# A change to a kernel

A Trainium2 kernel in Tile. Each change is traced through the code before it is run; then its result is given, and at the end why.

## The kernel

This version passes the check below.

~~~python
from contextlib import ExitStack
import numpy as np
import concourse.bass as bass
import concourse.tile as tile
from concourse import mybir
from concourse._compat import with_exitstack
F32 = mybir.dt.float32
I32 = mybir.dt.int32
AF = mybir.ActivationFunctionType
ALU = mybir.AluOpType
AX = mybir.AxisListType
PSUM = bass.MemoryType.PSUM
DRAM = bass.MemoryType.DRAM
P = 128
C = 256
NT = C // P
H = W = 64
L = H * W
WP = W + 2
R = 8
N = R * W
NB = N // P
NC = H // R
KK = 9
HEADS = 4
NOM = 27
ENTRIES = (H + 2) * WP + 1
ES = 2 * C
T = 8
KT = T + 2
NK = KT * KT
TC = W // T
NH = 2
GROUP = 8
EPS = 1e-5
SLOTS = NC * KK
BLOCKS = SLOTS * NB
SUM_AHEAD = 6
SCALE_AHEAD = SUM_AHEAD + 2
GATHERS = 10
LEAD = SUM_AHEAD + GATHERS
STEPS = 2 * SLOTS
STEPS_AHEAD = 12
STEPS_FIRST = 7 + 1
@with_exitstack
def preact_kernel(ctx: ExitStack, tc: tile.TileContext, a: dict, out: bass.AP):
    nc = tc.nc
    x = a["x"]
    B = x.shape[0]
    const = ctx.enter_context(tc.tile_pool(name="const", bufs=1))
    dram = ctx.enter_context(tc.tile_pool(name="dram", bufs=1, space=DRAM))
    image = const.tile([P, NT, L], F32, tag="x", name="x")
    kept = [dram.tile([P, NT, L], F32, tag=f"x1{i}", name=f"x1{i}") for i in range(2)]
    sources = x.rearrange("b (t p) l -> b p t l", p=P)
    def load_chunk(b, c, queue=nc.sync):
        s = slice(c * N, (c + 1) * N)
        queue.dma_start(image[:, :, s], sources[b][:, :, s])
    def const_tile(name, shape, queue=nc.scalar):
        t = const.tile(shape, F32, tag=name, name=name)
        queue.dma_start(t, a[name])
        return t
    for c in (0, 2, 4, 6, 7):
        load_chunk(0, c)
    gp = ctx.enter_context(tc.tile_pool(name="gp", bufs=GATHERS))
    w_qkv = [gp.tile([96, 4, C], F32, tag="g", name=f"w_qkv{i}") for i in range(2)]
    for i in range(2):
        nc.scalar.dma_start(w_qkv[i], a["w_qkv"][:, 4 * i : 4 * i + 4, :])
    w_kgT = gp.tile([96, 8, KK], F32, tag="g", name="w_kgT")
    nc.scalar.dma_start(w_kgT, a["w_kgT"])
    for c in (1, 3, 5):
        load_chunk(0, c, nc.scalar)
    alpha = const_tile("alpha", [P, 1])
    gmat = const_tile("gmat", [P, P])
    bkg = const_tile("bkg", [P, 1])
    w_qkvT = const_tile("w_qkvT", [P, NT, 3 * C])
    ident = const_tile("ident", [P, P])
    near_k = const_tile("near_k", [P, NK])
    spread = const_tile("spread", [P, NK], nc.sync)
    near = const_tile("near", [NK, T * T], nc.sync)
    turn_y = const_tile("turn_y", [P, 3, KK], nc.sync)
    turn_x = const_tile("turn_x", [P, 3, 3], nc.sync)
    beta = const_tile("beta", [P, 1], nc.sync)
    w_projT = const_tile("w_projT", [P, NT, C], nc.sync)
    w_off = const_tile("w_off", [P, NT, KK, 32], nc.sync)
    b_off = const_tile("b_off", [P, 1], nc.sync)
    base = const_tile("base", [P, NC * NB, 2 * KK], nc.sync)
    eps = const.tile([P, 1], F32, tag="eps", name="eps")
    nc.vector.memset(eps, EPS)
    one = const.tile([P, 1], F32, name="one")
    nc.vector.memset(one, 1.0)
    wts2 = []
    for i in range(2):
        t = const.tile([P, NB, HEADS, 32], F32, tag=f"wts{i}", name=f"wts{i}")
        nc.vector.memset(t, 0.0)
        wts2.append(t)
    xns = [const.tile([P, NT, R + 2, WP], F32, tag=f"xn{i}", name=f"xn{i}") for i in range(3)]
    for t in xns:
        nc.gpsimd.memset(t, 0.0)
    kt = const.tile([P, NT, R + 2, WP], F32, tag="k", name="k")
    vt = const.tile([P, NT, TC, KT, KT], F32, tag="v", name="v")
    nc.gpsimd.memset(kt, 0.0)
    nc.gpsimd.memset(vt, 0.0)
    w_effT = const.tile([P, NT, P // 2], F32, tag="w_effT", name="w_effT")
    nc.vector.memset(w_effT, 0.0)
    zero = gp.tile([P, 2 * ES], F32, tag="g", name="zero")
    nc.vector.memset(zero, 0.0)
    tables = []
    for i in range(min(2, B)):
        t = dram.tile([ENTRIES, ES], F32, tag=f"table{i}", name=f"table{i}")
        tables.append(t)
        nc.sync.dma_start(t[:WP], zero[:WP, :ES])
        nc.sync.dma_start(
            t[WP - 1 : WP - 1 + H * WP].rearrange("(r x) e -> r (x e)", x=WP)[:, : 2 * ES],
            zero[:H],
        )
        for o in range(H * WP, ENTRIES, P):
            n = min(P, ENTRIES - o)
            nc.sync.dma_start(t[o : o + n], zero[:n, :ES])
    w_conv = const_tile("w_conv", [P, NT, KK, C], nc.sync)
    p1 = ctx.enter_context(tc.tile_pool(name="p1", bufs=1))
    p2 = ctx.enter_context(tc.tile_pool(name="p2", bufs=2))
    wp = ctx.enter_context(tc.tile_pool(name="wp", bufs=4))
    ps_a = ctx.enter_context(tc.tile_pool(name="ps_a", bufs=4, space=PSUM))
    ps_t = ctx.enter_context(tc.tile_pool(name="ps_t", bufs=2, space=PSUM))
    ps_o = ctx.enter_context(tc.tile_pool(name="ps_o", bufs=NT, space=PSUM))
    def psum_a(name):
        return ps_a.tile([P, 512], F32, tag="a", name=name)
    class Norm:
        def __init__(self, stats, name):
            self.name = name
            self.mv = mv = p1.tile([P, NT, 2], F32, tag="mv", name=f"mv_{name}")
            for ct in range(NT):
                nc.vector.bn_aggr(mv[:, ct, :], stats[:, ct].rearrange("p c s -> p (c s)"))
        def means(self):
            mv, name = self.mv, self.name
            ps = psum_a(f"gn_{name}")
            nc.tensor.matmul(ps[:, 0:NT], gmat, mv[:, :, 0], start=True, stop=True)
            self.gn = gn = p2.tile([P, 3, NT], F32, tag="gn", name=f"gn_{name}")
            nc.vector.tensor_copy(gn[:, 0, :], ps[:, 0:NT])
            self.d = d = p1.tile([P, NT], F32, tag="gnd", name=f"gnd_{name}")
            nc.vector.tensor_sub(d, mv[:, :, 0], gn[:, 0, :])
            nc.vector.tensor_mul(d, d, d)
            nc.vector.tensor_add(d, d, mv[:, :, 1])
        def ready(self):
            gn, name = self.gn, self.name
            ps = psum_a(f"gv_{name}")
            nc.tensor.matmul(ps[:, 0:NT], gmat, self.d, start=True, stop=True)
            std = p1.tile([P, NT], F32, tag="gns", name=f"gns_{name}")
            nc.scalar.activation(std, ps[:, 0:NT], AF.Sqrt, bias=eps)
            nc.vector.reciprocal(gn[:, 1, :], std)
            nc.vector.scalar_tensor_tensor(
                gn[:, 2, :], gn[:, 0, :], -1.0, gn[:, 1, :], ALU.mult, ALU.mult
            )
            return gn
    def folded():
        ps = psum_a("eff")[:, : NT * HEADS * KK].rearrange(
            "p (c h k) -> p c h k", c=NT, h=HEADS
        )
        for ct in range(NT):
            for h in range(HEADS):
                for i in range(2):
                    nc.tensor.matmul(
                        ps[:, ct, h, :],
                        w_qkv[h // 2][:, 2 * (h % 2) + i, ct * P : (ct + 1) * P],
                        w_kgT[:, 2 * h + i, :],
                        start=(i == 0),
                        stop=(i == 1),
                    )
        return ps
    def fold(ps):
        for ct in range(NT):
            nc.vector.tensor_scalar(
                w_effT[:, ct, 0 : HEADS * KK],
                ps[:, ct].rearrange("p h k -> p (h k)"),
                alpha,
                None,
                ALU.mult,
            )
        nc.vector.tensor_scalar(bkg, bkg, alpha, None, ALU.mult)
    def normed(xt, gn, c, at, above=None, cts=range(NT)):
        xn = xns[at]
        lo, hi = max(0, R * c - 1), min(H, R * c + R + 1)
        if above is not None:
            kept = 2 if c + 1 < NC else 1
            lo += kept
            nc.vector.tensor_scalar(
                xn[:, :, 0:kept, 1 : W + 1],
                xns[above][:, :, R : R + kept, 1 : W + 1],
                one,
                None,
                ALU.mult,
            )
        if c == 0 and 0 in cts:
            nc.vector.memset(xn[:, :, 0, :], 0.0)
        if c == NC - 1 and 0 in cts:
            nc.vector.memset(xn[:, :, R + 1, :], 0.0)
        even = lo + (hi - lo) // 2 * 2
        for a, b in [(lo, even)] + [(even, hi)] * (even < hi):
            o = a - (R * c - 1)
            for ct in cts:
                nc.vector.tensor_scalar(
                    xn[:, ct, o : o + b - a, 1 : W + 1],
                    xt[:, ct, a * W : b * W].rearrange("p (r w) -> p r w", w=W),
                    gn[:, 0, ct : ct + 1],
                    gn[:, 1, ct : ct + 1],
                    ALU.subtract,
                    ALU.mult,
                )
        return xn
    def strided(t, step, n, offset, size):
        ap = [list(d) for d in t.ap]
        return bass.AP(
            tensor=t.tensor, offset=t.offset + offset, ap=[ap[0], [step, n], *ap[1:-1], [1, size]]
        )
    def window(t, ct, k):
        dy, dx = divmod(k, 3)
        if ct is None:
            return t[:, :, dy : dy + R, dx : dx + W]
        return t[:, ct, dy : dy + R, dx : dx + W]
    stats0: dict = {}
    norm0: dict = {}
    def first_stats(b, c):
        if c == 0:
            stats0[b] = p2.tile([P, NT, NC, 6], F32, tag="stats0", name=f"stats0_{b}")
        for ct in range(NT):
            nc.vector.bn_stats(
                stats0[b][:, ct, c, :], image[:, ct, c * N : (c + 1) * N]
            )
        if c == NC - 1:
            norm0[b] = Norm(stats0[b], f"0_{b}")
    class Attention:
        G = NB * HEADS
        def __init__(self, b, c, xn, stats):
            self.c, self.u, self.xn, self.stats = c, f"{b}_{c}", xn, stats
            self.xt, self.b = image, b
        def q(self, m):
            if m == 0:
                self.qt = p1.tile([P, NT, N], F32, tag="q", name=f"q_{self.u}")
            ps = psum_a(f"psq_{self.u}_{m}")
            for ct in range(NT):
                nc.tensor.matmul(
                    ps,
                    w_qkvT[:, ct, m * P : (m + 1) * P],
                    window(self.xn, ct, 4),
                    start=(ct == 0),
                    stop=(ct == NT - 1),
                )
            nc.scalar.copy(
                self.qt[:, m].rearrange("p (t y x) -> p y t x", y=T, x=T),
                ps.rearrange("p (y t x) -> p y t x", y=T, x=T),
            )
        def carry_k(self):
            if self.c + 1 < NC:
                nc.scalar.copy(kt[:, :, 0:2, :], kt[:, :, R : R + 2, :])
        def carry_v(self):
            if self.c + 1 < NC:
                nc.scalar.copy(
                    vt[:, :, :, 0:2, :].rearrange("p c t y x -> p (c t) (y x)"),
                    vt[:, :, :, R : R + 2, :].rearrange("p c t y x -> p (c t) (y x)"),
                )
        def keyed(self, which, m, to):
            for lo, hi in [(0, 2)] * (self.c == 0) + [(2, R + 2)]:
                ps = psum_a(f"ps{'qkv'[which]}_{self.u}_{lo}_{m}")
                o = which * C + m * P
                for ct in range(NT):
                    nc.tensor.matmul(
                        ps[:, : (hi - lo) * W],
                        w_qkvT[:, ct, o : o + P],
                        self.xn[:, ct, lo:hi, 1 : W + 1],
                        start=(ct == 0),
                        stop=(ct == NT - 1),
                    )
                to(lo, hi, ps[:, : (hi - lo) * W].rearrange("p (r w) -> p r w", w=W))
        def k(self, m):
            self.keyed(
                1, m, lambda lo, hi, ps: nc.scalar.copy(kt[:, m, lo:hi, 1 : W + 1], ps)
            )
        def v(self, m):
            def to(lo, hi, ps):
                nc.scalar.copy(
                    vt[:, m, 1 : TC - 1, lo:hi, :], strided(ps, T, TC - 2, T - 1, KT)
                )
                nc.scalar.copy(
                    strided(vt[:, m, 0, lo:hi, :], (TC - 1) * NK - 1, 2, 1, KT - 1),
                    strided(ps, W - KT + 1, 2, 0, KT - 1),
                )
            self.keyed(2, m, to)
        def products(self, jj):
            if jj == 0:
                self.qk = p1.tile([P, NB, NT, 2, NK], F32, tag="qk", name=f"qk_{self.u}")
            qk = self.qk
            self.both = both = [psum_a(f"qk_{self.u}_{jj}_{h}") for h in range(2)]
            for ct in range(NT):
                for j in range(2):
                    for t in range(2):
                        o = 2 * (2 * jj + j) + t
                        for h in range(2):
                            r = slice(64 * h, 64 * h + 64)
                            n = (2 * j + ct) * NK
                            nc.tensor.matmul(
                                both[h][64 * t : 64 * t + 64, n : n + NK],
                                self.qt[r, ct, o * T * T : (o + 1) * T * T],
                                kt[r, ct, :, T * o : T * o + KT],
                                start=True,
                                stop=True,
                            )
            o = 4 * (jj + 1) * T * T
            holds[:] = [self.qt[:, NT - 1, o - 1 : o]]
        def masked(self, jj):
            for h in range(2):
                nc.vector.tensor_mul(
                    self.qk[:, 2 * jj : 2 * jj + 2, :, h, :],
                    self.both[h][:, : 4 * NK].rearrange("p (j c k) -> p j c k", j=2, c=NT),
                    near_k.unsqueeze(1).unsqueeze(1).to_broadcast([P, 2, NT, NK]),
                )
        def logits_1(self):
            G = self.G
            qk = self.qk.rearrange("p j c h (y x) -> p (j c h y) x", x=KT)
            by = p1.tile([P, G * KT, 3], F32, tag="tw", name=f"by_{self.u}")
            nc.vector.tensor_reduce(
                by, qk[:, :, 0:9].rearrange("p g (a x) -> p g x a", x=3), AX.X, ALU.add
            )
            nc.vector.tensor_add(by[:, :, 0], by[:, :, 0], qk[:, :, 9])
            self.by = by.rearrange("p (g y) x -> p g (y x)", y=KT)
        def logits_2(self):
            G, by = self.G, self.by
            self.lt = lt = p1.tile([P, G, KK], F32, tag="lt", name=f"lt_{self.u}")
            nc.vector.tensor_reduce(
                lt, by[:, :, 0:27].rearrange("p g (a k) -> p g k a", k=KK), AX.X, ALU.add
            )
            nc.vector.tensor_add(lt[:, :, 0:3], lt[:, :, 0:3], by[:, :, 27:30])
        def generated(self):
            ps = psum_a(f"gen_{self.u}")
            for ct in range(NT):
                nc.tensor.matmul(
                    ps[64 * ct : 64 * ct + 64, :],
                    w_effT[:, ct],
                    window(self.xn, ct, 4),
                    start=True,
                    stop=True,
                )
            self.gs = gs = p1.tile([P, N], F32, tag="gs", name=f"gs_{self.u}")
            nc.scalar.activation(
                gs.rearrange("p (t y x) -> p y t x", y=T, x=T),
                ps.rearrange("p (y t x) -> p y t x", y=T, x=T),
                AF.Identity,
                bias=bkg,
            )
        def turned(self):
            ps = psum_a(f"gt_{self.u}")
            for j in range(NB):
                nc.tensor.transpose(
                    ps[:, j * P : (j + 1) * P], self.gs[:, j * P : (j + 1) * P], ident
                )
            self.gt = ps
        def summed(self):
            ps, n = self.gt, HEADS * KK
            self.kb = kb = p1.tile([P, self.G, KK], F32, tag="kb", name=f"kb_{self.u}")
            nc.vector.tensor_reduce(
                kb.rearrange("p (j h) k -> p j (h k)", j=NB),
                ps.rearrange("p (j c k) -> p j k c", j=NB, c=NT)[:, :, 0:n],
                AX.X,
                ALU.add,
            )
        def softmax_1(self):
            G, u, lt = self.G, self.u, self.lt
            mx = p1.tile([P, G], F32, tag="mx", name=f"mx_{u}")
            nc.vector.tensor_reduce(mx, lt, AX.X, ALU.max)
            nc.vector.tensor_sub(lt, lt, mx.unsqueeze(2).to_broadcast([P, G, KK]))
            nc.scalar.activation(lt, lt, AF.Exp)
        def softmax_2(self):
            G, e = self.G, self.lt
            sm = p1.tile([P, G], F32, tag="sm", name=f"sm_{self.u}")
            nc.vector.tensor_reduce(sm, e, AX.X, ALU.add)
            nc.vector.reciprocal(sm, sm)
            nc.vector.tensor_mul(e, e, sm.unsqueeze(2).to_broadcast([P, G, KK]))
        def twisted(self):
            G, kb, u = self.G, self.kb, self.u
            tw = p1.tile([P, G, 3, KK], F32, tag="tw", name=f"tw_{u}")
            nc.vector.tensor_mul(
                tw,
                kb.unsqueeze(2).to_broadcast([P, G, 3, KK]),
                turn_y.unsqueeze(1).to_broadcast([P, G, 3, KK]),
            )
            nc.vector.tensor_reduce(
                kb.rearrange("p g (a x) -> p g a x", a=3),
                tw.rearrange("p g a (y x) -> p g a x y", y=3),
                AX.X,
                ALU.add,
            )
            tw = p1.tile([P, G * 3, 3, 3], F32, tag="tw", name=f"tx_{u}")
            nc.vector.tensor_mul(
                tw,
                kb.rearrange("p g (a x) -> p (g a) x", a=3)
                .unsqueeze(2)
                .to_broadcast([P, G * 3, 3, 3]),
                turn_x.unsqueeze(1).to_broadcast([P, G * 3, 3, 3]),
            )
            nc.vector.tensor_reduce(
                kb.rearrange("p g (a c) -> p (g a) c", c=3), tw, AX.X, ALU.add
            )
        def softmax_3(self):
            nc.vector.scalar_tensor_tensor(
                wts2[self.c % 2].rearrange("p j h k -> p (j h) k")[:, :, 0:KK],
                self.lt,
                beta,
                self.kb,
                ALU.mult,
                ALU.add,
            )
        def weights(self):
            ps = psum_a(f"w_{self.u}")
            for j in range(NB):
                nc.tensor.transpose(
                    ps[:, j * P : (j + 1) * P],
                    wts2[self.c % 2][:, j].rearrange("p h k -> p (h k)"),
                    ident,
                )
            self.wsb = p1.tile([P, N], F32, tag="gs", name=f"wsb_{self.u}")
            nc.scalar.copy(self.wsb, ps)
        def spread_weights(self):
            self.wk = []
            for h in range(HEADS):
                ps = psum_a(f"wk_{self.u}_{h}")
                nc.tensor.matmul(
                    ps[:NK],
                    spread[32 * h : 32 * h + KK],
                    self.wsb[32 * h : 32 * h + KK],
                    start=True,
                    stop=True,
                )
                wk = p2.tile([NK, N], F32, tag="wk", name=f"wk_{self.u}_{h}", bufs=HEADS)
                nc.vector.tensor_mul(
                    wk.rearrange("p (t n) -> p t n", n=T * T),
                    ps[:NK].rearrange("p (t n) -> p t n", n=T * T),
                    near.unsqueeze(1).to_broadcast([NK, TC, T * T]),
                )
                self.wk.append(wk)
        def keys(self, i):
            self.vk = p1.tile([NK, TC // NH, C], F32, tag="vk", name=f"vk_{self.u}_{i}")
            for j in range(TC // NH // 2):
                ps = psum_a(f"vk_{self.u}_{i}_{j}")
                for t in range(2):
                    o = TC // NH * i + 2 * j + t
                    for ct in range(NT):
                        nc.tensor.transpose(
                            ps[:NK, t * C + ct * P : t * C + (ct + 1) * P],
                            vt[:, ct, o].rearrange("p y x -> p (y x)"),
                            ident,
                        )
                nc.scalar.copy(
                    self.vk[:, 2 * j : 2 * j + 2, :].rearrange("p t c -> p (t c)"), ps[:NK]
                )
        def weighted(self, i):
            n = N // NH
            if i == 0:
                self.acc = p1.tile([P, NT, N], F32, tag="q", name=f"acc_{self.u}")
            av = psum_a(f"av_{self.u}_{i}").rearrange("p (m n) -> p m n", m=NT)
            for g in range(2):
                for t in range(TC // NH):
                    for h in range(2):
                        o = 64 * (2 * g + h)
                        nc.tensor.matmul(
                            av[64 * h : 64 * h + 64, g, t * T * T : (t + 1) * T * T],
                            self.vk[:, t, o : o + 64],
                            self.wk[2 * g + h][:, i * n + t * T * T : i * n + (t + 1) * T * T],
                            start=True,
                            stop=True,
                        )
            nc.scalar.copy(self.acc[:, :, i * n : (i + 1) * n], av)
            holds[:] = [self.vk[:, TC // NH - 1, C - 1 : C]]
        def project(self, m):
            ps = psum_a(f"proj_{self.u}_{m}")
            for ct in range(NT):
                nc.tensor.matmul(
                    ps,
                    w_projT[:, ct, m * P : (m + 1) * P],
                    self.acc[:, ct].rearrange("p (t y x) -> p y t x", y=T, x=T),
                    start=(ct == 0),
                    stop=(ct == NT - 1),
                )
            return ps
        def add(self, m, ps):
            x1 = self.xt[:, m, self.c * N : (self.c + 1) * N]
            nc.vector.tensor_add(x1, ps, x1)
        def second_stats(self):
            for ct in range(NT):
                nc.vector.bn_stats(
                    self.stats[:, ct, self.c, :],
                    self.xt[:, ct, self.c * N : (self.c + 1) * N],
                )
            if self.b + 1 == B:
                return
            s = slice(self.c * N, (self.c + 1) * N)
            nc.sync.dma_start(kept[self.b % 2][:, :, s], self.xt[:, :, s])
    def attention(b):
        xt = image
        first, only = b == 0, b + 1 == B
        jobs, due[:] = due[:], []
        gn = norm0[b]
        gn.means()
        for job in jobs[:1]:
            job()
        stats = p2.tile([P, NT, NC, 6], F32, tag="stats", name=f"stats1_{b}")
        yield None
        gn = gn.ready()
        yield None
        xn = normed(xt, gn, 0, 2)
        for job in jobs[1:2]:
            job()
        yield None
        d = added = None
        for c in range(NC):
            if c != 1:
                a_ = Attention(b, c, xn, stats)
                a_.q(0)
                if c == 0:
                    for job in jobs[2:3]:
                        job()
                if added:
                    added.second_stats()
                if c in (2, 4, 5, 6, 7) or only and c > 2:
                    yield None
                    if c == 2:
                        for job in jobs[4:5]:
                            job()
                a_.q(1)
                yield None if c in (0, 2) else "quiet"
            else:
                a_ = follows
            ahead_of = c + 1 < NC
            at = 2 * (c % 2)
            a_.k(0)
            if ahead_of:
                xn = normed(xt, gn, c + 1, at, cts=(0,))
            yield None if ahead_of else "quiet"
            a_.k(1)
            if ahead_of:
                normed(xt, gn, c + 1, at, cts=(1,))
            yield None if ahead_of else "quiet"
            if d and not first:
                d.keys(0)
            a_.products(0)
            if c == 0:
                for job in jobs[3:4]:
                    job()
            yield None if c == 0 else "quiet"
            a_.generated()
            a_.masked(0)
            yield None
            a_.products(1)
            a_.turned()
            yield "quiet"
            if d:
                d.weighted(0)
            else:
                a_.v(0)
            a_.masked(1)
            a_.summed()
            yield None
            a_.logits_1()
            a_.carry_k()
            if d:
                d.keys(1)
                d.carry_v()
                yield None
                a_.v(0)
                a_.logits_2()
                a_.softmax_1()
                yield None
                d.weighted(1)
                a_.twisted()
            else:
                a_.v(1)
                a_.logits_2()
                yield None
                a_.softmax_1()
                a_.twisted()
                follows = Attention(b, 1, xn, stats)
                follows.q(0)
            yield None
            if d:
                a_.v(1)
            else:
                follows.q(1)
            a_.softmax_2()
            a_.softmax_3()
            yield None
            if d:
                d.add(0, d.project(0))
                yield None
            a_.weights()
            if only and c == 2:
                yield "quiet"
            if d:
                d.add(1, d.project(1))
                added = d
            yield None
            a_.spread_weights()
            if first:
                a_.keys(0)
            yield None
            d = a_
        if not first:
            d.keys(0)
        added.second_stats()
        yield None
        d.weighted(0)
        yield "quiet"
        d.keys(1)
        yield "quiet"
        d.weighted(1)
        yield "quiet"
        if not first:
            later[0]()
        yield "quiet"
        d.add(0, d.project(0))
        d.add(1, d.project(1))
        d.second_stats()
        gn = Norm(stats, f"1_{b}")
        yield None
        if not first:
            later[1]()
        yield "quiet"
        gn.means()
        yield None
        gn.ready()
        yield gn.gn
    def prepare(b, gn):
        xt = image
        entries = tables[b % 2][: (H + 2) * WP].rearrange("(r x) e -> r x e", x=WP)
        zs: dict = {}
        def flat(c):
            zs[c] = []
            for ct in range(NT):
                z = p2.tile([P, N], F32, tag="wk", name=f"z_{b}_{c}_{ct}", bufs=HEADS)
                nc.scalar.activation(
                    z.rearrange("p (i h w) -> p h i w", h=2, w=W),
                    xt[:, ct, c * N : (c + 1) * N].rearrange("p (h i w) -> p h i w", h=2, w=W),
                    AF.Identity,
                    scale=gn[:, 1, ct : ct + 1],
                    bias=gn[:, 2, ct : ct + 1],
                )
                zs[c].append(z)
        def to_table(c):
            z = zs.pop(c)
            tag = ("qk", "vk", "q")[c % 3]
            ts = p1.tile([P, R // 2, C], F32, tag=tag, name=f"ts_{b}_{c}")
            for i in range(0, R // 2, 2):
                ps = psum_a(f"ptab_{b}_{c}_{i}").rearrange("p (j e) -> p j e", j=2)
                for j in range(2):
                    for ct in range(NT):
                        nc.tensor.transpose(
                            ps[:, j, ct * P : (ct + 1) * P],
                            z[ct][:, (i + j) * P : (i + j + 1) * P],
                            ident,
                        )
                nc.scalar.copy(ts[:, i : i + 2, :], ps)
            y = R * c
            for h in range(2):
                t = ts[W * h : W * h + W]
                ap = [list(d) for d in t.ap]
                pairs = bass.AP(
                    tensor=t.tensor, offset=t.offset, ap=[ap[0], [C, R // 2 - 1], [1, 2 * C]]
                )
                o = y + 1 + R // 2 * h
                nc.sync.dma_start(
                    entries[o : o + R // 2 - 1, 1 : W + 1].rearrange("r x e -> x r e"), pairs
                )
            for r, e, i in [(y + R // 2, 0, R // 2 - 1), (y, C, 0)]:
                for h in range(2):
                    nc.sync.dma_start(
                        entries[r + R // 2 * h, 1 : W + 1, e : e + C],
                        ts[W * h : W * h + W, i, :],
                    )
        class Offsets:
            def __init__(self, c, xn):
                self.c, self.xn = c, xn
            def part(self, lo, hi):
                if lo == 0:
                    self.ps = psum_a(f"om_{b}_{self.c}")
                for n in range(lo, hi):
                    k, ct = divmod(n, NT)
                    tail = n - (KK * NT - 2)
                    for half in range(1 if tail < 0 else 2):
                        g = n % 4 if tail < 0 else tail + 2 * half
                        cols, ys = slice(0, N), slice(0, R)
                        if tail >= 0:
                            cols = slice(half * N // 2, (half + 1) * N // 2)
                            ys = slice(half * R // 2, (half + 1) * R // 2)
                        nc.tensor.matmul(
                            self.ps[32 * g : 32 * g + 32, cols],
                            w_off[:, ct, k, :],
                            window(self.xn, ct, k)[:, ys],
                            start=(n < 4),
                            stop=(tail >= 0),
                        )
                if hi == KK * NT:
                    self.om = p1.tile([P, N], F32, tag="gs", name=f"om_{b}_{self.c}")
                    nc.scalar.activation(self.om, self.ps, AF.Identity, bias=b_off)
            def first(self):
                self.part(0, 8)
            def rest(self):
                self.part(8, KK * NT)
            def all(self):
                self.part(0, KK * NT)
            def turned(self, at=0):
                c = self.c
                ps = psum_a(f"omt_{b}_{c}")
                for j in range(NB):
                    nc.tensor.transpose(
                        ps[:, j * P : (j + 1) * P], self.om[:, j * P : (j + 1) * P], ident
                    )
                if at == 0:
                    turns[:] = [
                        p2.tile([P, 2 * NB, NOM], F32, tag="omt", name=f"omt_{b}_{c}", bufs=3)
                    ]
                nc.vector.tensor_reduce(
                    turns[0][:, at * NB : (at + 1) * NB],
                    ps.rearrange("p (b g o) -> p b o g", b=NB, g=4)[:, :, 0:NOM],
                    AX.X,
                    ALU.add,
                )
                return turns[0]
            def positions(self):
                positions(self.c, self.turned())
        turns: list = []
        def positions(c, omt, many=1):
            u = f"{b}_{c}"
            n = many * NB
            omt = omt[:, 0:n]
            def small(name, *shape, dt=F32):
                t = p1.tile([P, 2 * NB, *shape], dt, tag=name, name=f"{name}_{u}")
                return t[:, 0:n]
            mk = small("mk", KK)
            nc.scalar.activation(mk, omt[:, :, 18:27], AF.Sigmoid)
            pos = small("pos", 2 * KK)
            nc.vector.tensor_add(pos, omt[:, :, 0:18], base[:, c * NB : c * NB + n, :])
            nc.vector.tensor_scalar(pos, pos, -1.0, float(H), ALU.max, ALU.min)
            pi = small("pi", 2 * KK, dt=I32)
            nc.vector.tensor_copy(pi, pos)
            gt = small("gt", 2 * KK)
            nc.vector.tensor_sub(gt, pos, pi)
            fr = small("fr", KK, 2, 2).rearrange("p b k x y -> p (b k) x y")
            pos2 = pos.rearrange("p b (k d) -> p (b k) d", d=2)
            gt2 = gt.rearrange("p b (k d) -> p (b k) d", d=2)
            nc.vector.scalar_tensor_tensor(
                fr[:, :, :, 1], gt2, 0.0, gt2, ALU.is_lt, ALU.add
            )
            fl = small("fl", 2 * KK)
            fl2 = fl.rearrange("p b (k d) -> p (b k) d", d=2)
            nc.vector.tensor_sub(fl2, pos2, fr[:, :, :, 1])
            nc.vector.tensor_scalar(fr[:, :, :, 0], fr[:, :, :, 1], -1.0, 1.0, ALU.mult, ALU.add)
            nc.vector.tensor_mul(
                fr[:, :, 0, :],
                fr[:, :, 0, :],
                mk.rearrange("p b k -> p (b k)").unsqueeze(2).to_broadcast([P, n * KK, 2]),
            )
            idx = wp.tile([P, 2 * NB, KK], I32, tag="idx", name=f"idx_{u}")[:, 0:n]
            wt = wp.tile([P, 2 * NB, KK, 4], F32, tag="wt", name=f"wt_{u}")[:, 0:n]
            for m in range(many):
                found[b, c + m] = tuple(t[:, m * NB : (m + 1) * NB] for t in (idx, wt))
            nc.vector.tensor_mul(
                wt.rearrange("p b k (x y) -> p (b k) x y", y=2),
                fr[:, :, 0, :].unsqueeze(2).to_broadcast([P, n * KK, 2, 2]),
                fr[:, :, 1, :].unsqueeze(3).to_broadcast([P, n * KK, 2, 2]),
            )
            fi = small("fi", KK).rearrange("p b k -> p (b k)")
            nc.vector.tensor_scalar(
                fi, fl2[:, :, 0], float(WP * ES), float((WP + 1) * ES), ALU.mult, ALU.add
            )
            nc.vector.scalar_tensor_tensor(
                idx.rearrange("p b k -> p (b k)"),
                fl2[:, :, 1],
                float(ES),
                fi,
                ALU.mult,
                ALU.add,
            )
        xn = normed(xt, gn, 0, 0)
        flat(0)
        yield
        if b > 0:
            later[2]()
        yield
        if b + 1 == B:
            to_table(0)
            flat(1)
            yield
            o = Offsets(0, xn)
            o.all()
            flat(2)
            yield
            for c in range(1, NC):
                to_table(c)
                if c == 1:
                    o.positions()
                if c + 2 < NC:
                    flat(c + 2)
                if 1 < c < 6:
                    yield
                yield
            done = taken[b]
            for c, h in zip(range(1, NC), (1, 8, 13, 43, 48, 79, 84)):
                while done < STEPS + STEPS_AHEAD + h:
                    yield
                    done += 1
                o = Offsets(c, normed(xt, gn, c, c % 3))
                yield
                o.first()
                yield
                o.rest()
                yield
                o.positions()
                yield
                done += 4
            return
        def next_normed(c):
            xn = normed(xt, gn, c, c % 3, (c - 1) % 3)
            if c > NC - 4:
                flat(c)
            if c == 1:
                load_chunk(b + 1, 0)
            load_chunk(b + 1, c)
            return xn
        o, pairs = None, {}
        def turn(o):
            pairs[o.c // 2] = o.turned(o.c % 2)
        xn = {0: xn}
        def normed_at(c, part):
            for n in {
                (NC - 4, 0): [NC - 3],
                (NC - 4, 1): [NC - 2],
                (NC - 3, 0): [NC - 1],
            }.get((c, part), [c + 1] if part and c < NC - 4 else []):
                xn[n] = next_normed(n)
        for c in range(NC - 2):
            to_table(c)
            if o:
                turn(o)
            if c == 2:
                positions(0, pairs[0], 2)
            if c <= NC - 4:
                flat(c + 1)
            normed_at(c, 0)
            yield
            o = Offsets(c, xn[c])
            o.all()
            if c > 0:
                first_stats(b + 1, c - 1)
            normed_at(c, 1)
            yield
        to_table(NC - 2)
        six = Offsets(NC - 2, xn[NC - 2])
        first_stats(b + 1, NC - 3)
        yield
        to_table(NC - 1)
        turn(o)
        first_stats(b + 1, NC - 2)
        yield
        six.part(0, 6)
        first_stats(b + 1, NC - 1)
        yield
        six.part(6, 12)
        o = Offsets(NC - 1, xn[NC - 1])
        later[:] = [o.first, o.rest, o.positions]
        due[:] = [
            lambda: six.part(12, KK * NT),
            lambda: turn(six),
            lambda: positions(2, pairs[1], 2),
            lambda: positions(4, pairs[2], 2),
            lambda: positions(6, pairs[3]),
        ]
        yield "quiet"
    found: dict = {}
    later: list = []
    due: list = []
    taken: dict = {}
    def fronts():
        for b in range(B):
            gn = None
            taken[b] = 0
            for got in attention(b):
                gn = got
                taken[b] += 1
                yield got == "quiet"
            for got in prepare(b, gn):
                taken[b] += 1
                yield got == "quiet"
    state: dict = {}
    rows: dict = {}
    sums: dict = {}
    holds: list = []
    marks = const.tile([P, 2], F32, name="marks")
    held, rest = (marks[:, i : i + 1] for i in range(2))
    pause = const.tile([P, 160], F32, name="pause")
    def gather(i):
        if i >= B * BLOCKS:
            return
        b, n = divmod(i, BLOCKS)
        c, k, j = n // NB // KK, n // NB % KK, n % NB
        g = gp.tile([P, 4 * C], F32, tag="g", name=f"g_{i}")
        nc.gpsimd.indirect_dma_start(
            out=g,
            out_offset=None,
            in_=tables[b % 2],
            in_offset=bass.IndirectOffsetOnAxis(ap=found[b, c][0][:, j, k : k + 1], axis=1),
        )
        rows[i] = g
    def scale(i):
        if i >= B * BLOCKS:
            return
        b, n = divmod(i, BLOCKS)
        c, k, j = n // NB // KK, n // NB % KK, n % NB
        s = gp.tile([P, C], F32, tag="s", name=f"s_{i}", bufs=NB + SUM_AHEAD)
        g, w = rows.pop(i), found[b, c][1][:, j, k]
        nc.scalar.activation(s, g[:, 0:C], AF.Copy, scale=w[:, 0:1])
        sums[i] = s, g, w
    def sum_corners(i):
        work = [sums[n] for n in (i, i + 1) if n in sums]
        for q in range(1, 4):
            for s, g, w in work:
                nc.vector.scalar_tensor_tensor(
                    s, g[:, q * C : (q + 1) * C], w[:, q : q + 1], s, ALU.mult, ALU.add
                )
    def ahead(i):
        scale(i + SCALE_AHEAD)
        scale(i + SCALE_AHEAD + 1)
        if state.pop("quiet", False) or i >= (B - 1) * BLOCKS:
            nc.vector.memset(rest, 0.0)
        sum_corners(i + SUM_AHEAD)
    def gathers(i):
        if holds:
            nc.gpsimd.memset(holds.pop(), 0.0)
        last = i >= (B - 1) * BLOCKS
        if last and i % NB == 0:
            nc.gpsimd.tensor_copy(held, state["v", i // NB % SLOTS][:, NT - 1, N - 1 : N])
        for n in range(2):
            gather(i + LEAD + n)
            if last:
                nc.gpsimd.memset(pause, 0.0)
    def transposes(b, n):
        c, k = divmod(n, KK)
        u = f"{b}_{c}_{k}"
        pt = [ps_t.tile([P, NB, P], F32, tag="t", name=f"pt_{u}_{ct}") for ct in range(NT)]
        for j in range(NB):
            s = sums.pop(b * BLOCKS + NB * n + j)[0]
            for ct in range(NT):
                nc.tensor.transpose(pt[ct][:, j, :], s[:, ct * P : (ct + 1) * P], ident)
        v = p2.tile([P, NT, N], F32, tag="vt", name=f"vt_{u}")
        for ct in range(NT):
            nc.scalar.copy(v[:, ct, :], pt[ct].rearrange("p b n -> p (b n)"))
        state["v", n] = v
    def product(b, n, m):
        c, k = divmod(n, KK)
        if k == KK // 2 and m == 0:
            if b + 1 < B:
                r = p1.tile([P, NT, N], F32, tag="r", name=f"r_{b}_{c}")
                nc.sync.dma_start(r, kept[b % 2][:, :, c * N : (c + 1) * N])
                state["r"] = r
        if k == 0:
            state["po"] = state.get("po", [None] * NT)[:]
            if b + 1 == B and c % 2:
                state["po"][m] = psum_a(f"po_{b}_{c}_{m}")
            else:
                state["po"][m] = ps_o.tile([P, 512], F32, tag="o", name=f"po_{b}_{c}_{m}")
        po, v = state["po"], state["v", n]
        if m == NT - 1:
            del state["v", n]
        for ct in range(NT):
            nc.tensor.matmul(
                po[m],
                w_conv[:, ct, k, m * P : (m + 1) * P],
                v[:, ct, :],
                start=(k == 0 and ct == 0),
                stop=(b + 1 < B and k == KK - 1 and ct == NT - 1),
            )
        if b + 1 == B and k == KK - 1:
            x1 = image[:, m, c * N : (c + 1) * N]
            nc.tensor.matmul(po[m], ident, x1, start=False, stop=True)
    def finished(b, c, m):
        if m == 0:
            state["y"] = p1.tile([P, NT, N], F32, tag="y", name=f"y_{b}_{c}")
        nc.scalar.copy(state["y"][:, m], state["po"][m])
    def stored(b, c, m=slice(0, NT)):
        r = state["y"][:, m]
        if b + 1 < B:
            r, y = state["r"][:, m], r
            nc.vector.tensor_add(r, y, r)
        nc.sync.dma_start(
            out[b].rearrange("(t p) l -> p t l", p=P)[:, m, c * N : (c + 1) * N], r
        )
    ordered = {
        mybir.EngineType.PE,
        mybir.EngineType.Activation,
        mybir.EngineType.DVE,
        mybir.EngineType.Pool,
    }
    with tc.manual_schedule(engines=ordered):
        ps = folded()
        for c in (0, 2, 1, 4, 3, 6, 5, 7):
            first_stats(0, c)
        fold(ps)
        steps = fronts()
        for n in range(STEPS):
            next(steps, None)
        for n in range(STEPS_FIRST - 4):
            next(steps, None)
        for i in range(GATHERS):
            gather(i)
        for i in range(0, SUM_AHEAD, 2):
            if i == 0:
                scale(0)
                scale(1)
            scale(i + 2)
            scale(i + 3)
            sum_corners(i)
            gather(i + GATHERS)
            gather(i + GATHERS + 1)
            for n in range(2 if i == 0 else 1):
                next(steps, None)
        done = STEPS + STEPS_FIRST
        last = None
        for n in range(B * SLOTS + 1):
            late, last = last, None
            if n > 0 and n % KK == 0:
                last = divmod(n // KK - 1, NC)
            for m in range(NT):
                if n < B * SLOTS:
                    if m == 0:
                        transposes(*divmod(n, SLOTS))
                    if not last:
                        ahead(NB * n + 2 * m)
                if late and m == 0:
                    stored(*late)
                if n > 0:
                    product(*divmod(n - 1, SLOTS), m)
                if last:
                    finished(*last, m)
                    ahead(NB * n + 2 * m)
                    if n == B * SLOTS:
                        stored(*last, slice(m, m + 1))
                h = NT * n + m + 1
                goal = h * STEPS + min(h, STEPS) * (STEPS_AHEAD - STEPS_FIRST)
                while (done - STEPS - STEPS_FIRST) * STEPS < goal:
                    state["quiet"] = next(steps, True)
                    done += 1
                if n < B * SLOTS:
                    gathers(NB * n + 2 * m)
def _constants():
    p = np.arange(P)
    k = np.arange(KK)
    f = np.float32
    gmat = (p[:, None] // GROUP == p[None] // GROUP).astype(f) / f(GROUP)
    key, at = np.arange(NK), np.arange(T * T)
    ky, kx = key // KT, key % KT
    dy, dx = ky[:, None] - at // T, kx[:, None] - at % T
    near = ((dy >= 0) & (dy <= 2) & (dx >= 0) & (dx <= 2)).astype(f)
    spread = np.zeros((P, NK), f)
    for g in range(HEADS):
        spread[32 * g + ky % 3 * 3 + kx % 3, key] = 1
    a, i = np.arange(3)[:, None], np.arange(3)
    turns = ((i + np.arange(3)[:, None, None] - a) % 3 == 0).astype(f)
    turn_y = np.repeat(turns[p % (T * T) // T % 3], 3, axis=2)
    turn_x = turns[p % T % 3]
    base = np.zeros((P, NC * NB, KK, 2), f)
    base[..., 0] = (2 * np.arange(NC * NB)[None, :, None] + p[:, None, None] // W) + k // 3 - 1
    base[..., 1] = (p[:, None, None] % W) + k % 3 - 1
    return {
        "gmat": gmat,
        "spread": spread,
        "near": near,
        "near_k": np.concatenate([near.T, near.T]),
        "turn_y": turn_y,
        "turn_x": turn_x,
        "base": base.reshape(P, NC * NB, 2 * KK),
        "ident": np.eye(P, dtype=f),
    }
def _laid_out(x, w_qkv, w_kg, b_kg, alpha, beta, w_proj, w_off, b_off, w):
    off = np.zeros((P, NT, KK, 32), np.float32)
    off[..., :NOM] = w_off.reshape(NOM, NT, P, KK).transpose(2, 1, 3, 0)
    boff = np.zeros((P, 1), np.float32)
    boff[:NOM, 0] = b_off
    bkg = np.zeros((P, 1), np.float32)
    bkg[: HEADS * KK, 0] = b_kg.reshape(HEADS * KK)
    return {
        "x": x.reshape(x.shape[0], C, L),
        "w_qkvT": w_qkv.reshape(3 * C, NT, P).transpose(2, 1, 0),
        "w_qkv": w_qkv.reshape(8, 96, C).transpose(1, 0, 2),
        "w_kgT": w_kg.reshape(HEADS, KK, 2, 96).transpose(3, 0, 2, 1).reshape(96, 8, KK),
        "bkg": bkg,
        "alpha": np.broadcast_to(alpha.reshape(1, 1), (P, 1)),
        "beta": np.broadcast_to(beta.reshape(1, 1), (P, 1)),
        "w_projT": w_proj.reshape(C, NT, P).transpose(2, 1, 0),
        "w_off": off,
        "b_off": boff,
        "w_conv": w.reshape(C, NT, P, KK).transpose(2, 1, 3, 0),
    }
def kernel(**inputs):
    import concourse.bacc as _bacc
    from concourse.bass_utils import run_bass_kernel_spmd as _run
    v = {n.split("_conv_")[-1]: np.asarray(t) for n, t in inputs.items()}
    arrays = {f"in_{n}_dram": np.ascontiguousarray(t) for n, t in {**_laid_out(**v), **_constants()}.items()}
    nc = _bacc.Bacc("TRN2", target_bir_lowering=False, num_devices=1)
    args = {
        n[3:-5]: nc.dram_tensor(n, t.shape, mybir.dt.from_np(t.dtype), kind="ExternalInput").ap()
        for n, t in arrays.items()
    }
    b = v["x"].shape[0]
    out = nc.dram_tensor("out_0_dram", (b, C, L), F32, kind="ExternalOutput").ap()
    with tile.TileContext(nc) as tc:
        preact_kernel(tc, args, out)
    r = _run(nc, [arrays], core_ids=[0])
    return r.results[0]["out_0_dram"].reshape(b, C, H, W)
~~~

## The check

Each version is built for the chip and then run in the instruction-level simulator with its race detector on. The run must end, and the outputs must be finite and agree with the reference within bounds. A version can fail by a data race, a semaphore race, a deadlock, NaN or inf, wrong values, a read of memory that it has not written, or a refusal by the build. The simulator fills memory that was never written with NaN and refuses most reads of bytes that still belong to an earlier tile. Tile gives a tile its slot at its first write; tiles of one tag take their slots in the order in which the code first writes them, while other ready work may be reordered; a deadlock over slots is found when the kernel is built.

## Change 1, to the kernel above

~~~diff
--- before.py
+++ after.py
@@ -495,7 +495,7 @@
             nc.sync.dma_start(kept[self.b % 2][:, :, s], self.xt[:, :, s])
     def attention(b):
         xt = image
-        first, only = b == 0, b + 1 == B
+        first = b == 0
         jobs, due[:] = due[:], []
         gn = norm0[b]
         gn.means()
@@ -519,7 +519,7 @@
                         job()
                 if added:
                     added.second_stats()
-                if c in (2, 4, 5, 6, 7) or only and c > 2:
+                if c in (2, 4, 5, 6, 7):
                     yield None
                     if c == 2:
                         for job in jobs[4:5]:
@@ -590,8 +590,6 @@
                 d.add(0, d.project(0))
                 yield None
             a_.weights()
-            if only and c == 2:
-                yield "quiet"
             if d:
                 d.add(1, d.project(1))
                 added = d
@@ -725,6 +723,7 @@
             def positions(self):
                 positions(self.c, self.turned())
         turns: list = []
+        more = b + 1 < B
         def positions(c, omt, many=1):
             u = f"{b}_{c}"
             n = many * NB
@@ -783,45 +782,14 @@
         if b > 0:
             later[2]()
         yield
-        if b + 1 == B:
-            to_table(0)
-            flat(1)
-            yield
-            o = Offsets(0, xn)
-            o.all()
-            flat(2)
-            yield
-            for c in range(1, NC):
-                to_table(c)
-                if c == 1:
-                    o.positions()
-                if c + 2 < NC:
-                    flat(c + 2)
-                if 1 < c < 6:
-                    yield
-                yield
-            done = taken[b]
-            for c, h in zip(range(1, NC), (1, 8, 13, 43, 48, 79, 84)):
-                while done < STEPS + STEPS_AHEAD + h:
-                    yield
-                    done += 1
-                o = Offsets(c, normed(xt, gn, c, c % 3))
-                yield
-                o.first()
-                yield
-                o.rest()
-                yield
-                o.positions()
-                yield
-                done += 4
-            return
         def next_normed(c):
             xn = normed(xt, gn, c, c % 3, (c - 1) % 3)
             if c > NC - 4:
                 flat(c)
-            if c == 1:
+            if more and c == 1:
                 load_chunk(b + 1, 0)
-            load_chunk(b + 1, c)
+            if more:
+                load_chunk(b + 1, c)
             return xn
         o, pairs = None, {}
         def turn(o):
@@ -846,23 +814,44 @@
             yield
             o = Offsets(c, xn[c])
             o.all()
-            if c > 0:
+            if more and c > 0:
                 first_stats(b + 1, c - 1)
             normed_at(c, 1)
             yield
         to_table(NC - 2)
         six = Offsets(NC - 2, xn[NC - 2])
-        first_stats(b + 1, NC - 3)
+        if more:
+            first_stats(b + 1, NC - 3)
         yield
         to_table(NC - 1)
         turn(o)
-        first_stats(b + 1, NC - 2)
+        if more:
+            first_stats(b + 1, NC - 2)
         yield
         six.part(0, 6)
-        first_stats(b + 1, NC - 1)
+        if more:
+            first_stats(b + 1, NC - 1)
         yield
         six.part(6, 12)
         o = Offsets(NC - 1, xn[NC - 1])
+        if not more:
+            yield
+            six.part(12, KK * NT)
+            positions(2, pairs[1], 2)
+            yield
+            turn(six)
+            yield
+            for n in range(0, KK * NT, 6):
+                o.part(n, n + 6)
+                if n == 6:
+                    positions(4, pairs[2], 2)
+                yield
+            turn(o)
+            for n in range(8):
+                yield
+            positions(6, pairs[3], 2)
+            yield
+            return
         later[:] = [o.first, o.rest, o.positions]
         due[:] = [
             lambda: six.part(12, KK * NT),
@@ -875,24 +864,19 @@
     found: dict = {}
     later: list = []
     due: list = []
-    taken: dict = {}
     def fronts():
         for b in range(B):
             gn = None
-            taken[b] = 0
             for got in attention(b):
                 gn = got
-                taken[b] += 1
                 yield got == "quiet"
             for got in prepare(b, gn):
-                taken[b] += 1
                 yield got == "quiet"
     state: dict = {}
     rows: dict = {}
     sums: dict = {}
     holds: list = []
-    marks = const.tile([P, 2], F32, name="marks")
-    held, rest = (marks[:, i : i + 1] for i in range(2))
+    rest = const.tile([P, 1], F32, name="rest")
     pause = const.tile([P, 160], F32, name="pause")
     def gather(i):
         if i >= B * BLOCKS:
@@ -932,9 +916,7 @@
     def gathers(i):
         if holds:
             nc.gpsimd.memset(holds.pop(), 0.0)
-        last = i >= (B - 1) * BLOCKS
-        if last and i % NB == 0:
-            nc.gpsimd.tensor_copy(held, state["v", i // NB % SLOTS][:, NT - 1, N - 1 : N])
+        last = i + LEAD >= (B - 1) * BLOCKS
         for n in range(2):
             gather(i + LEAD + n)
             if last:
~~~

### Trace

1. The diff, hunk by hunk.
   - `attention`: `only` goes, and with it one extra yield at c=2 and one at c=3 of the last image.
   - `prepare`: `more` is added. The special last-image branch, its `taken` pacing and its per-chunk `positions` go.
   - `load_chunk` and `first_stats` for b+1 are guarded by `more`.
   - A `not more` tail is added: `six.part(12, ...)`, `positions(2/4/6, ..., 2)`, `turn(six)`, `o.part` in thirds, `turn(o)`, eight bare yields. Tags touched include "a" (PSUM), "gs", "omt", "idx", "wt".
   - `marks` becomes `rest` [P,1]; `held` and its Pool copy from `state["v", ...]` go.
   - `last` in `gathers` becomes true 16 blocks earlier.

2. Names. `taken`, `held`, `marks` and `only` have no reader left in the printed code. `more` is assigned before `next_normed` can run. `rest` is a whole tile, and `nc.vector.memset(rest, 0.0)` stays legal on SBUF. The last image returns before setting `later` and `due`; no later attention reads them. Its own `later[0..2]` and `jobs` come from the image before.

3. Yields of attention: 3 before the loop; chunks 12, 13, 15, 14, then 15 four times, making 114; 9 after. That is 126. A non-last `prepare` gives 2 + 12 + 4 = 18, total 144 = `STEPS`. The last image now also has 126, then 2 + 12 + 3 = 17, then the tail: 18 at the bare yield, 19 `positions(2)`, 20 `turn(six)`, 21 to 23 the thirds, 24 to 31 the eight yields, 32 `positions(6)`. Its image-local steps end at 158.

4. Does a last-image gather precede its index or table writes? After the first 144 h values, `done` is 156 + h, so with h' counted from the last image's first slot the local step is 156 + h'. `gathers` issues blocks 2h'+14 and 2h'+15, so block 0 comes at h' = -7, step 149. `positions(0, pairs[0], 2)` sits at step 126+7 = 133 and the final `to_table(NC - 1)` at step 142. Chunk 2 is block 72, at h' = 29; its indices are step 145. Chunk 4's are step 148 and chunks 6 and 7's step 158, at h' = 2, while block 216 comes at h' = 101. For B = 2 the ramp gives 152+137+4 = 293 at h=137, local 149 again. Every `found` key exists in time, and the table writes precede the gathers in program order.

5. "idx" and "wt" have 4 slots. The previous image makes five tiles: K0, K2, K4, K6, K7; the last makes L0, L2, L4, L6. L0 takes K2's slot at h' = -23; gathers are then at previous-image block 256 and sums at about 250, past chunk 3. L2 takes K4's at h' = -11, with sums to about 271, past 216. L4 takes K6's (chunk 6 alone, ending at 252) at h' = -8, with sums past 270. L6 takes K7's, whose last weight is read for block 287, summed around h' = -3. L6 is written at h' = 2. `for n in range(8): yield` supplies exactly this margin; without it step 150 would come at h' = -6, before those reads were issued. No slot wait points forward.

6. "omt" has 3 slots. pairs[0] is consumed at step 133, before pairs[3] is first written at step 20 of prepare. `positions(2, pairs[1], 2)` runs in step 19, even earlier than that. pairs[2] holds chunks 4 (turned at loop c=5) and 5 (`turn(o)` before `o` is rebound). `turn(six)` writes half 0 of pairs[3]; `turn(o)` with `o.c % 2 == 1` writes half 1 of the same `turns[0]`. So `positions(6, pairs[3], 2)` reads 2*NB written rows, and `base` is sliced 24:32 of 32.

7. Offsets parts. `six.part(0,6)`, `(6,12)`, `(12,18)` cover 18 products; `start=(n < 4)` opens four 32-partition quadrants. The Trainium skill's PSUM page says first-matmul clearing works on the bank by quadrants written, so the four groups do not clear each other. At the end tail 0 and 1 split into halves over the four g values, without start. `o` follows the same sequence. `om` under "gs" for six is written at 19 and read at 20; for o written at 23 and read at 24. No slot is reused before its read.

8. PSUM "a" has 4 slots, and odd last-image chunks hold two for `po`. Does that meet the front? The product for chunk 1 starts at slot 10, h' = 21; the front ends at h' = 2. Even chunks use `ps_o`. No crowding.

9. `holds` and doubled steps. When two steps run in one h, an old vk or q tile could be memset after its successor is written. Doubles fall at h = 1, 37, 73, 109: image-1 local steps (9,10), (46,47), (83,84), (120,121). If B = 2 these hit the shifted layout: products(1) then v(0) with no d; k(1) then keys(0)/products(0); weighted(1) then v(1); keys(1) then weighted(1). None puts weighted(0) and the following keys(1) in one h. With larger B the last image has no doubles.

10. xn and image. Loop c=5 normalises chunk 7 into xns[1] after Offsets(4) used it; six reads xns[0], o reads xns[1], with no later overwrite. `flat(5)` is made twice at c=4; the first pair is unread and its slots go to flat(6). With `if more`, `image` is never reloaded, so `nc.tensor.matmul(po[m], ident, x1, ...)` still reads the attended values.

11. Removed waits. The `held` copy made Pool wait for `v`. The gathers' real dependences are `g` slot release, idx and the table, all traced by tile accesses. The earlier `pause` memsets only rewrite a private tile on Pool. So its removal changes pace, not order of data.

12. Weighing: no fault was found. The riskiest new access is L6 in K7's slot, closed by the eight yields that place it at h' = 2. Remaining doubt lies in slot cycles over in-order queues and unseen batch size. The forecast is that it passes.

Verdict before the run: it passes the check (chance of passing: 88 in 100).

### Result

The version passed the check.

## Why change 1 passed

A near version deadlocked:

~~~text
DeadlockException: Deadlock detected!
Tile wt_7_6_45774 (needed by I-45775, InstTensorTensor from kernel.py::762) is waiting for a slot of tag 'wt' of pool 'wp' (bufs=4); all of that tag's slots are held by wt_6_7_44617, wt_7_0_44909, wt_7_2_45531, wt_7_4_45645.
Tile g_2022_45801 (needed by I-45804, InstDMACopy from kernel.py::886) is waiting for a slot of tag 'g' of pool 'gp' (bufs=10); all of that tag's slots are held by g_2012_45603, g_2013_45607, g_2014_45650, g_2015_45654, g_2016_45695, g_2017_45700, g_2018_45723, g_2019_45728, g_2020_45779, g_2021_45784.
If the tiles on a line above must be live at the same time, raise bufs= for their tag or give some of them another tag.
[cut]
~~~

From that version to this one:

~~~diff
--- before.py
+++ after.py
@@ -848,5 +848,6 @@
                 yield
             turn(o)
-            yield
+            for n in range(8):
+                yield
             positions(6, pairs[3], 2)
             yield
~~~

The image-7 front is laid out so that `positions(6, pairs[3], 2)` comes late, and `for n in range(8): yield` keeps it so. In that call `wt` needs a fifth tile of a four-slot tag, in the slot of `wt_6_7`, which serves blocks 1980 to 2015. DVE is in `ordered`, so its work is kept in the written order; a `wt` write that waits there also holds back every later `sum_corners`.

The passing code puts `positions(6, ...)` at local step 158. The loop reaches it at h' = 2 (local step 156 + h'). `sum_corners` of block 2015, the last reader of `wt_6_7`, is written at h' = -3, ahead of it.

The near version has one yield, which puts it at step 151, h' = -5. By then sums are written only to block 2011. Those of 2012 to 2015 lie behind the waiting `wt` write, yet they must read `wt_6_7` before its slot frees. The message agrees: `wt_7_6` waits on `wt_6_7` and three others, and `g_2012` to `g_2021` are held, so `g_2022` waits. The rule, a slot is freed only after the last access to its tile and DVE keeps the written order, fits the code and the message.

On a chip. No chip run of this version is shown, and a pass in the simulator leaves that open.

The trace in hindsight. The forecast was right, and by the true cause. Step 5 decided it: the last `wt` tile takes `wt_6_7`'s slot and the eight yields place it after block 2015's sums. One phrase there is false: the eight yields supply "exactly this margin". By the count, the first safe step is 153, at h' = -3, since `ahead` precedes the steps in a slot; that is three yields, so eight leave five spare (three: not run). Its h' = -6 for no yields is right; the near version's one yield gives -5. The "unseen batch size" doubt is settled: the tile names give B = 8, with last blocks 2016 to 2303. The doubt over slot cycles is settled for this build only.

To carry over. When a front is re-paced under a fixed engine order, compute for each new tile of a full tag whether the last readers of the slot it takes are written before its first write on that engine.
